# A change to a kernel

A Trainium2 kernel in Tile for eight cores. Each change is traced through the code before it is run; then its result is given, and at the end why.

## The inputs

From the reference program:

~~~python
kernel_name = 'mk_macaron_d1_jaxref_r8_36e828'
~~~

The reference program's inputs, by name, type and shape, before any split over the cores:

~~~text
L0_attn_x: bfloat16 [4, 1024, 128]
L0_attn_W_qkv: bfloat16 [128, 128]
L0_attn_W_o: bfloat16 [128, 128]
L0_ffn_ln_g: bfloat16 [128]
L0_ffn_ln_b: bfloat16 [128]
L0_ffn_router_w: bfloat16 [128, 8]
L0_ffn_eg: bfloat16 [8, 128]
L0_ffn_eb: bfloat16 [8, 128]
L0_ffn_W1: bfloat16 [8, 128, 512]
L0_ffn_b1: bfloat16 [8, 512]
L0_ffn_W2: bfloat16 [8, 128, 512]
L0_ffn_b2: bfloat16 [8, 512]
L0_ffn_Wo: bfloat16 [8, 512, 128]
L0_ffn_bo: bfloat16 [8, 128]
~~~

## The kernel

This version passes the check below.

~~~python
import concourse.bass as bass
import concourse.tile as tile
from concourse import mybir
from concourse.dve_ops import TENSOR_ADD_SAT, TENSOR_MUL_SAT
from concourse.libnrt import (
    PhysicalAddress,
    get_dma_mask_from_physical,
    logical_to_physical_core_id,
)
from concourse.kernels.custom_comms.operand import DstId, remote_transfer
A = mybir.ActivationFunctionType
OP = mybir.AluOpType
F32 = mybir.dt.float32
F32R = mybir.dt.float32r
BF = mybir.dt.bfloat16
F16 = mybir.dt.float16
EPS = 1e-5
NE = 8
G8 = [list(range(8))]
ISQ = 1.0 / 8.0**0.5
def input_shard_spec():
    return {
        "L0_attn_x": (("core_a", "core_b"), "hbm", None),
        "L0_attn_W_qkv": ("hbm", None),
    }
def send(tc, cc, sem, target, src, slot, neng, only=None):
    for arm in tc.SwitchCoreId([mybir.EngineType.Pool], n=512):
        rank = arm.logical % 8
        tgt = target(rank)
        if tgt is None:
            continue
        dst = logical_to_physical_core_id(arm.logical - rank + tgt, arm.node_id_4, trn_type="TRN2")
        pa = PhysicalAddress.from_phys(dst)
        mask = get_dma_mask_from_physical(arm.pa.phys, dst)
        engines = [e for e in range(16) if mask >> e & 1]
        engines = engines[(rank * neng) % len(engines):][:neng] if neng < len(engines) else engines
        cc.remote_dma_fused(
            [
                remote_transfer(
                    dst_ids=[DstId(rid=pa.rid, pnc=pa.pnc)],
                    dma_engine_mask=sum(1 << e for e in engines),
                    remote_sem=sem.sem,
                    src=src,
                    dst=slot(rank),
                )
            ]
        )
def kernel(tc, ins, outs):
    nc = tc.nc
    x_in, w_qkv, w_o = ins["L0_attn_x"], ins["L0_attn_W_qkv"], ins["L0_attn_W_o"]
    g_in, b_in, r_in = ins["L0_ffn_ln_g"], ins["L0_ffn_ln_b"], ins["L0_ffn_router_w"]
    eg_in, eb_in = ins["L0_ffn_eg"], ins["L0_ffn_eb"]
    w1_in, b1_in, w2_in, b2_in = ins["L0_ffn_W1"], ins["L0_ffn_b1"], ins["L0_ffn_W2"], ins["L0_ffn_b2"]
    wo_in, bo_in = ins["L0_ffn_Wo"], ins["L0_ffn_bo"]
    out = outs[0]
    with tc.sbuf_pool(name="const", bufs=1) as cp:
        def ct(shape, dt, name):
            return cp.tile(shape, dt, name=name)
        V, P, S, T, Y = nc.vector, nc.gpsimd, nc.scalar, nc.tensor, nc.sync
        DVE, POOL, PE, ACT = mybir.EngineType.DVE, mybir.EngineType.Pool, mybir.EngineType.PE, mybir.EngineType.Activation
        xb = ct([128, 4, 128], BF, "xb")
        Y.dma_start(out=xb[:], in_=x_in[0].rearrange("(p c) d -> p c d", c=4))
        gb = ct([128, 2, 128], BF, "gb")
        S.dma_start(out=gb[:, 0, :], in_=g_in[:].partition_broadcast(128))
        S.dma_start(out=gb[:, 1, :], in_=b_in[:].partition_broadcast(128))
        stage = ct([88, 128], BF, "stage")
        Y.dma_start(out=stage[64:72, :], in_=eg_in[:, :])
        Y.dma_start(out=stage[72:80, :], in_=eb_in[:, :])
        S.dma_start(out=stage[32:64, :], in_=b2_in.rearrange("e (c h) -> (e c) h", h=128))
        Y.dma_start(out=stage[0:32, :], in_=b1_in.rearrange("e (c h) -> (e c) h", h=128))
        rt = ct([128, NE], BF, "rt")
        S.dma_start(out=rt[:], in_=r_in[:, :])
        Y.dma_start(out=stage[80:88, :], in_=bo_in[:, :])
        b1row = ct([128, NE * 4, 128], BF, "b1row")
        wq = ct([64, 128], BF, "wq")
        wot = ct([128, 2, 64], BF, "wot")
        half = Y.partition_id() % 2
        Y.dma_start(out=wq[:], in_=w_qkv[:, :])
        Y.dma_start(out=wot[:, 0, :], in_=w_o[:, bass.ds(half * 64, 64)])
        Y.dma_start(out=wot[:, 1, :], in_=w_o[:, bass.ds(64 - half * 64, 64)])
        mhalf = ct([128, 4], F32, "mhalf")
        warm = ct([128, 1], F32, "warm")
        ident = ct([128, 128], F32, "ident")
        identb = ct([128, 128], BF, "identb")
        identh = ct([128, 128], F16, "identh")
        ones = ct([128, 512], BF, "ones")
        hmask = ct([128, 2], F32, "hmask")
        neg20 = ct([128, 1], F32, "neg20")
        rtf = ct([128, NE], F32, "rtf")
        x0 = ct([128, 4, 128], F32, "x0")
        x1 = ct([128, 4, 128], F32, "x1")
        x2 = ct([128, 4, 128], F32, "x2")
        b2c = ct([128, 32], F32, "b2c")
        b2r = ct([128, 32], F32, "b2r")
        ege = ct([128, 24], F32, "ege")
        wqT = ct([128, 64], BF, "wqT")
        wqp = ct([128, 2, 4, 32], BF, "wqp")
        wotT = ct([64, 2, 128], BF, "wotT")
        every = ct([128, 8, 512], BF, "every")
        va = [ct([128, 4, 8, 32], F16, f"va{hf}") for hf in range(2)]
        res = ct([128, 4, 128], BF, "res")
        gdram = {t: nc.dram_tensor("gates" + t, [NE, 4, 128], F32) for t in "12"}
        def setup_early():
            V.memset(ident[:], 0.0)
            V.memset(warm[:], 0.0)
            V.memset(mhalf[:], -0.5)
            V.memset(neg20[:], -20.0)
            S.activation(warm[:], warm[:], A.Silu)
            P.affine_select(out=ident[:], in_=ident[:], compare_op=OP.not_equal, fill=1.0, base=0, pattern=[[-1, 128]], channel_multiplier=1)
            V.memset(b1row[:], 0.0)
            S.dma_start(out=b1row[0:1], in_=b1_in.rearrange("(o e) (c h) -> o (e c) h", o=1, h=128))
            V.memset(ones[:], 1.0)
            V.tensor_copy(identb[:], ident[:])
            S.copy(x0[:], xb[:])
            S.copy(rtf[:], rt[:])
        def setup_mid(pp):
            st = pp.tile([128, 88], BF, name="st")
            T.transpose(st[:], stage[:], identb[0:88, 0:88])
            V.tensor_copy(ege[:], st[:, 64:88])
            V.tensor_copy(b2r[:], st[:, 32:64])
            V.tensor_scalar(b2c[:], st[:, 32:64], 20.0, None, op0=OP.add)
        def setup_late(pp):
            V.tensor_copy(identh[:], ident[:])
            V.memset(hmask[:], 0.0)
            for k in range(4):
                V.memset(hmask[32 * k : 32 * k + 32, k % 2 : k % 2 + 1], 1.0)
            V.memset(wqp[:], 0.0)
            t12 = pp.tile([128, 256], BF, name="st")
            T.transpose(t12[:, 0:64], wq[:], identb[0:64, 0:64])
            t3 = pp.tile([64, 2, 128], BF, name="st")
            for a in range(2):
                T.transpose(t3[:, a, :], wot[:, a, :], identb[:])
            V.tensor_copy(wqT[:], t12[:, 0:64])
            V.tensor_copy(wqp[:, :, :, 0:8].rearrange("p g k f -> p (g k) f"), wqT[:].rearrange("p (h f) -> p h f", f=8))
            V.tensor_copy(wotT[:], t3[:])
        def bn(mv, src, c, wp):
            bs = wp.tile([128, 6], F32, name=f"bs{c}")
            V.bn_stats(bs[:], src[:, c, :])
            return bs
        def stats(wp, src, tag):
            mv = wp.tile([128, 4, 2], F32, name="mv" + tag)
            bss = []
            for c in range(4):
                bss.append(bn(mv, src, c, wp))
                if c:
                    V.bn_aggr(mv[:, c - 1, :], bss[c - 1][:])
            V.bn_aggr(mv[:, 3, :], bss[3][:])
            return mv
        def rstd(wp, mv, s1, s2, tag):
            v = wp.tile([128, 4], F32, name="v" + tag)
            V.tensor_scalar(v[:], mv[:, :, 1], s1, s2, op0=OP.mult, op1=OP.add)
            r = wp.tile([128, 4], F32, name="r" + tag)
            P.tensor_tensor(r[:], v[:], mhalf[:], op=OP.pow)
            return r
        def load1(w, e, parts="21o"):
            w1, w2, wo = w
            if "2" in parts:
                P.dma_start(out=w2[:, e, :], in_=w2_in[e])
            if "1" in parts:
                P.dma_start(out=w1[:, e, :], in_=w1_in[e])
            if "o" in parts:
                P.dma_start(out=wo[:, e], in_=wo_in[e].rearrange("(c h) d -> h c d", h=128))
        def ffn(xl, xs, acc, tag, w, XD, direct, mv=None):
            first = tag == "1"
            w1, w2, wo = w
            with tc.sbuf_pool(name="f" + tag, bufs=1) as wp, tc.sbuf_pool(name="fw" + tag, bufs=3) as hp, tc.sbuf_pool(name="fy" + tag, bufs=4) as yp_:
                xeT = [wp.tile([128, 512], XD, name=f"xe{e}") for e in range(NE)]
                G = wp.tile([128, NE, 512], F32, name="G")
                accT = wp.tile([128, 512], F32, name="accT")
                gate = wp.tile([128, NE, 4], F32, name="gate")
                with tc.psum_pool(name="py" + tag, bufs=2) as py:
                    with tc.psum_pool(name="pr" + tag, bufs=1) as pp, tc.manual_schedule(engines={DVE, POOL, PE}):
                        if first:
                            setup_early()
                            load1(w, 0)
                            load1(w, 1, "21")
                        mv = stats(wp, xl, "a") if mv is None else mv
                        r = rstd(wp, mv, 1.0 + EPS, EPS * EPS, "a")
                        xf = wp.tile([128, 4, 128], F32, name="xf")
                        xc = wp.tile([128, 4, 128], F32, name="xc")
                        for c in range(4):
                            V.scalar_tensor_tensor(xc[:, c, :], xl[:, c, :], mv[:, c, 0:1], gb[:, 0, :], op0=OP.subtract, op1=OP.mult)
                        if first:
                            setup_mid(pp)
                            load1(w, 1, "o")
                            load1(w, 2, "2")
                        mv2 = wp.tile([128, 4, 2], F32, name="mvb")
                        bss = []
                        for c in range(4):
                            V.scalar_tensor_tensor(xf[:, c, :], xc[:, c, :], r[:, c : c + 1], gb[:, 1, :], op0=OP.mult, op1=OP.add)
                            if c:
                                bss.append(bn(mv2, xf, c - 1, wp))
                        bss.append(bn(mv2, xf, 3, wp))
                        for c in range(4):
                            V.bn_aggr(mv2[:, c, :], bss[c][:])
                        r2 = rstd(wp, mv2, 1.0, EPS, "b")
                        if first:
                            load1(w, 2, "1o")
                            setup_late(pp)
                        z = wp.tile([128, 4, 128], F32, name="z")
                        xT = wp.tile([128, 4, 128], F32, name="xT")
                        zT = wp.tile([128, 512], F32, name="zT")
                        xps = pp.tile([128, 512], F32, name="xps")
                        for c in range(4):
                            T.transpose(xps[:, c * 128 : c * 128 + 128], xf[:, c, :], ident[:])
                        S.copy(xT[:], xps[:].rearrange("p (c t) -> p c t", c=4))
                        def logits(c0):
                            for c in (c0, c0 + 1):
                                T.matmul(lps[:, c, :], xT[:, c, :], rtf[:], start=True, stop=True)
                        zh = [pp.tile([128, 256], F32, name=f"z{b}") for b in range(2)]
                        lps = py.tile([128, 4, NE], F32, name="yp")
                        for c in range(4):
                            if c == 0:
                                logits(0)
                            V.tensor_scalar(z[:, c, :], xf[:, c, :], mv2[:, c, 0:1], r2[:, c : c + 1], op0=OP.subtract, op1=OP.mult)
                            T.transpose(zh[c // 2][:, (c % 2) * 128 : (c % 2) * 128 + 128], z[:, c, :], ident[:])
                            if c == 3:
                                logits(2)
                        V.tensor_scalar(xeT[0][:, 0:256], zh[0][:], ege[:, 0:1], ege[:, 8:9], op0=OP.mult, op1=OP.add)
                        S.activation(xeT[0][:, 256:512], zh[1][:], A.Identity, bias=ege[:, 8:9], scale=ege[:, 0:1])
                        S.copy(zT[:, 0:256], zh[0][:])
                        S.copy(zT[:, 256:512], zh[1][:])
                        for e in range(1, NE):
                            P.tensor_scalar(xeT[e][:], zT[:], ege[:, e : e + 1], ege[:, 8 + e : 9 + e], op0=OP.mult, op1=OP.add)
                            if first and 2 <= e < 7:
                                load1(w, e + 1)
                        if first:
                            P.memset(va[0][:], 1.0)
                            P.memset(va[1][:], 1.0)
                            P.memset(every[:], 0.0)
                        lg = wp.tile([128, 4, NE], F32, name="lg")
                        V.tensor_copy(lg[:], lps[:])
                        top = wp.tile([128, 4, 8], F32, name="top")
                        for c in range(4):
                            V.max(top[:, c, :], lg[:, c, :])
                        d = wp.tile([128, 4], F32, name="d")
                        V.tensor_tensor(d[:], top[:, :, 0], top[:, :, 1], op=OP.subtract)
                        t = wp.tile([128, 4, 1], F32, name="t")
                        S.activation(t[:, :, 0], d[:], A.Tanh, scale=0.5)
                        g2 = wp.tile([128, 4, 1], F32, name="g2")
                        t2 = wp.tile([128, 4, 1], F32, name="t2")
                        a1 = wp.tile([128, 4, NE], F32, name="a1")
                        gv = gate[:].rearrange("p e c -> p c e")
                        V.tensor_tensor(a1[:], lg[:], top[:, :, 1:2].to_broadcast([128, 4, NE]), op=OP.is_ge)
                        V.tensor_tensor(gv, lg[:], top[:, :, 0:1].to_broadcast([128, 4, NE]), op=OP.is_ge)
                        V.tensor_scalar(g2[:], t[:], -0.25, 0.25, op0=OP.mult, op1=OP.add)
                        V.tensor_scalar(t2[:], t[:], 0.5, None, op0=OP.mult)
                        V.tensor_tensor(a1[:], a1[:], g2[:].to_broadcast([128, 4, NE]), op=OP.mult)
                        V.tensor_tensor(gv, gv, t2[:].to_broadcast([128, 4, NE]), op=OP.mult)
                        V.tensor_tensor(gv, gv, a1[:], op=OP.add)
                        gT = py.tile([32, 128], F32, name="yp")
                        T.transpose(gT[:], gate[:].rearrange("p e c -> p (e c)"), ident[:])
                        gS = wp.tile([32, 128], F32, name="gS")
                        V.tensor_copy(gS[:], gT[:])
                        Y.dma_start(out=gdram[tag].rearrange("e c p -> (e c) p"), in_=gS[:])
                        for e in range(NE - 1):
                            Y.dma_start(out=G[:, e], in_=gdram[tag][e].rearrange("c p -> (c p)").partition_broadcast(128))
                    with tc.psum_pool(name="ph" + tag, bufs=3) as pp:
                        bo_ = lambda e, n: ege[:, 16 + e : 17 + e].to_broadcast([128, n])
                        for e in range(NE):
                            tail = e == NE - 1
                            hs = []
                            for j in range(2):
                                p2 = pp.tile([128, 2, 512], F32, name="ph")
                                p1 = pp.tile([128, 2, 512], F32, name="ph")
                                for k in range(2):
                                    c = 2 * j + k
                                    T.matmul(p2[:, k, :], w2[:, e, c * 128 : c * 128 + 128], xeT[e][:], start=True, stop=True)
                                for k in range(2):
                                    c = 2 * j + k
                                    T.matmul(p1[:, k, :], b1row[:, e * 4 + c, :], ones[:], start=True, stop=False)
                                    T.matmul(p1[:, k, :], w1[:, e, c * 128 : c * 128 + 128], xeT[e][:], start=False, stop=True)
                                u = hp.tile([128, 2, 512], F32, name="u")
                                s = hp.tile([128, 2, 512], F32 if first else F16, name="s")
                                h = hp.tile([128, 2, 512], XD, name="h")
                                i = e * 4 + 2 * j
                                if (e, j) in direct:
                                    V.custom_op(TENSOR_ADD_SAT, out=u[:], in0=p2[:], in1=b2r[:, i : i + 2].unsqueeze(2).to_broadcast([128, 2, 512]), s0=20.0, s1=-20.0)
                                    S.activation(s[:], u[:], A.Silu)
                                    V.custom_op(TENSOR_MUL_SAT, out=h[:], in0=s[:], in1=p1[:], s0=1e4, s1=-1e4)
                                else:
                                    for k in range(2):
                                        S.activation(u[:, k, :], p2[:, k, :], A.Relu, bias=b2c[:, i + k : i + k + 1])
                                    v = hp.tile([128, 2, 512], F32 if first else F16, name="v")
                                    for q in [slice(0, 256), slice(256, 512)] if tail and j else [slice(0, 512)]:
                                        S.activation(s[:, :, q], u[:, :, q], A.Silu, bias=neg20[:])
                                        if tail and j:
                                            continue
                                        V.scalar_tensor_tensor(v[:, :, q], s[:, :, q], 20.0, p1[:, :, q], op0=OP.min, op1=OP.mult)
                                        V.tensor_scalar(h[:, :, q], v[:, :, q], 1e4, -1e4, op0=OP.min, op1=OP.max)
                                hs.append(h)
                            if tail:
                                break
                            yp = py.tile([128, 512], F32, name="yp")
                            for c in range(4):
                                T.matmul(yp[:], wo[:, e, c, :], hs[c // 2][:, c % 2, :], start=(c == 0), stop=(c == 3))
                            yc = yp_.tile([128, 512], F32, name="yc")
                            V.custom_op(TENSOR_ADD_SAT, out=yc[:], in0=yp[:], in1=bo_(e, 512), s0=1e4, s1=-1e4)
                            dst = accT if e == 0 else yc
                            with tc.manual_schedule(engines={POOL}):
                                for q in [slice(0, 256), slice(256, 512)] if e == NE - 2 else [slice(0, 512)]:
                                    P.tensor_tensor(dst[:, q], yc[:, q], G[:, e, q], op=OP.mult)
                                    if e:
                                        P.tensor_tensor(accT[:, q], accT[:, q], yc[:, q], op=OP.add)
                        e = NE - 1
                        base = [pp.tile([128, 2, 512], F32, name="ph") for _ in range(2)]
                        yps = [py.tile([128, 512], F32, name="yp") for _ in range(2)]
                        ycs = [yp_.tile([128, 512], F32, name="yc") for _ in range(2)]
                        sb = [yp_.tile([128, 256], F32, name="sb") for _ in range(2)]
                        qs = [slice(0, 256), slice(256, 512)]
                        def wo_mm(b, cs):
                            for c in cs:
                                T.matmul(yps[b][:, 0:256], wo[:, e, c, :], hs[c // 2][:, c % 2, qs[b]], start=(c == 0), stop=(c == 3))
                        def old(b):
                            for k in range(2):
                                c = 2 * b + k
                                o = base[b][:, 0, 128 * k : 128 * k + 128]
                                T.matmul(o, ident[:], xs[:, c, :], start=True, stop=False)
                                T.matmul(o, accT[:, 128 * c : 128 * c + 128], ident[:], is_transpose=True, start=False, stop=True)
                            S.copy(sb[b][:], base[b][:, 0, 0:256])
                        def new(b):
                            for k in range(2):
                                T.transpose(base[b][:, 1, 128 * k : 128 * k + 128], ycs[b][:, 128 * k : 128 * k + 128], ident[:])
                            for k in range(2):
                                c = 2 * b + k
                                V.scalar_tensor_tensor(acc[:, c, :], base[b][:, 1, 128 * k : 128 * k + 128], gate[:, e, c : c + 1], sb[b][:, 128 * k : 128 * k + 128], op0=OP.mult, op1=OP.add)
                        with tc.manual_schedule(engines={PE, DVE}):
                            for b in range(2):
                                wo_mm(b, (0, 1))
                            for q in qs:
                                V.scalar_tensor_tensor(v[:, :, q], s[:, :, q], 20.0, p1[:, :, q], op0=OP.min, op1=OP.mult)
                                V.tensor_scalar(h[:, :, q], v[:, :, q], 1e4, -1e4, op0=OP.min, op1=OP.max)
                            for b in range(2):
                                wo_mm(b, (2, 3))
                                V.custom_op(TENSOR_ADD_SAT, out=ycs[b][:, 0:256], in0=yps[b][:, 0:256], in1=bo_(e, 256), s0=1e4, s1=-1e4)
                                old(b)
                            for b in range(2):
                                new(b)
        with tc.sbuf_pool(name="wt1", bufs=1) as w1p:
            wts = [w1p.tile([128, NE, 512], F32R, name="w1"), w1p.tile([128, NE, 512], F32R, name="w2"), w1p.tile([128, NE, 4, 128], F32R, name="wo")]
            ffn(xb, x0, x1, "1", wts, F32R, {(0, 0), (3, 0)})
        with tc.sbuf_pool(name="wt2", bufs=1) as w2p:
            wtb = [w2p.tile([128, NE, 512], BF, name="w1b"), w2p.tile([128, NE, 512], BF, name="w2b"), w2p.tile([128, NE, 4, 128], BF, name="wob")]
            with tc.sbuf_pool(name="att", bufs=1) as ap, tc.sbuf_pool(name="ep", bufs=1) as ep, tc.sbuf_pool(name="fin", bufs=2) as fp:
                n1 = ap.tile([128, 4, 128], F16, name="n1")
                nT = ap.tile([128, 512], F16, name="nT")
                nTo = ap.tile([128, 512], F16, name="nTo")
                S.activation(warm[:], x1[:, 0, 0:1], A.Exp, scale=0.0)
                with tc.psum_pool(name="pn", bufs=1) as pp, tc.manual_schedule(engines={DVE}):
                    mv = stats(ap, x1, "q")
                    r = rstd(ap, mv, 1.0, EPS, "q")
                    nmr = ap.tile([128, 4], F32, name="nmr")
                    for c in (0, 2):
                        V.tensor_scalar(n1[:, c, :], x1[:, c, :], mv[:, c, 0:1], r[:, c : c + 1], op0=OP.subtract, op1=OP.mult)
                        if c == 0:
                            V.scalar_tensor_tensor(nmr[:], mv[:, :, 0], -1.0, r[:], op0=OP.mult, op1=OP.mult)
                    for c in (1, 3):
                        S.activation(n1[:, c, :], x1[:, c, :], A.Identity, bias=nmr[:, c : c + 1], scale=r[:, c : c + 1])
                    for b in range(2):
                        nps = pp.tile([128, 256], F16, name=f"n{b}")
                        for c in range(2):
                            T.transpose(nps[:, c * 128 : c * 128 + 128], n1[:, 2 * b + c, :], identh[:])
                        if b:
                            S.copy(nT[:, 256:512], nps[:])
                        else:
                            V.tensor_copy(nT[:, 0:256], nps[:])
                with tc.collective(replica_groups=G8, shared_outs=[nTo[:]], sems=1, alternate_barrier_sems=True) as cc:
                    send(tc, cc, cc.sems[0], lambda r: r ^ 1, nT[:], lambda r: nTo[:], 16)
                    cc.wait_inc(cc.sems[0], 16, acquire=[nTo[:]])
                qT = [[ap.tile([128, 512], F16, name=f"qT{g}{hf}") for hf in range(2)] for g in range(2)]
                qz = [[ap.tile([128, 2, 512], F16, name=f"qz{g}{hf}") for hf in range(2)] for g in range(2)]
                at = ap.tile([128, 2, 4, 64], F16, name="at")
                ato = ap.tile([128, 4, 64], F16, name="ato")
                with tc.psum_pool(name="pS", bufs=2) as pS, tc.psum_pool(name="pT", bufs=1) as pT, tc.psum_pool(name="pO", bufs=1) as pO:
                    def project_q0():
                        w = wqp[:, 0].rearrange("p k f -> p (k f)")
                        for b in range(2):
                            q = slice(256 * b, 256 * b + 256)
                            qp = pO.tile([128, 512], F32, name=f"O{b}")
                            T.matmul(qp[:, 0:256], w, nT[:, q], start=True, stop=True)
                            if b:
                                S.copy(qT[0][0][:, q], qp[:, 0:256])
                            else:
                                V.tensor_copy(qT[0][0][:, q], qp[:, 0:256])
                        for q in (slice(0, 128), slice(128, 512)):
                            for par in range(2):
                                V.tensor_scalar(qz[0][0][:, par, q], qT[0][0][:, q], hmask[:, par : par + 1], None, op0=OP.mult)
                    def project_q(hf, nt, g):
                        qp = pO.tile([128, 512], F32, name="O0")
                        nc.tensor.matmul(qp[:], wqp[:, g].rearrange("p k f -> p (k f)"), nt[:], start=True, stop=True)
                        nc.vector.tensor_copy(qT[g][hf][:], qp[:])
                        for par in range(2):
                            nc.vector.tensor_scalar(qz[g][hf][:, par, :], qT[g][hf][:], hmask[:, par : par + 1], None, op0=OP.mult)
                    def project_v(hf, nt):
                        vp = pO.tile([128, 4, 64], F32, name="O1")
                        for c in range(4):
                            nc.tensor.matmul(vp[:, c, :], nt[:, c * 128 : c * 128 + 128], wqT[:], start=True, stop=True)
                        nc.vector.tensor_copy(va[hf][:, :, :, 0:8], vp[:].rearrange("p c (h f) -> p c h f", f=8))
                    def unit(g, E, i, lo, hi, kp):
                        hj = lo // 512
                        S = pS.tile([128, 2, 512], F32, name="S")
                        for k in range(2):
                            nc.tensor.matmul(
                                S[:, k, 0 : hi - lo],
                                qz[g][i // 4][64 * k : 64 * k + 64, kp, 128 * (i % 4) : 128 * (i % 4) + 128],
                                qT[g][hj][64 * k : 64 * k + 64, lo - 512 * hj : hi - 512 * hj],
                                start=True,
                                stop=True,
                                tile_position=(64 * k, 0),
                            )
                        nc.scalar.activation(E[i // 2][hj][:, i % 2, kp::2, lo - 512 * hj : hi - 512 * hj], S[:, :, 0 : hi - lo], A.Exp, scale=ISQ)
                    def flip(E, i, hj):
                        js = [jj for jj in range(4 * hj, 4 * hj + 4) if jj > i]
                        T = pT.tile([128, 2, 16, 64], BF, name="T")
                        for b in range(4 * len(js)):
                            jj, k = js[b // 4], b % 4
                            for r in range(2):
                                nc.tensor.transpose(
                                    T[:, r, b, :],
                                    E[i // 2][hj][64 * r : 64 * r + 64, i % 2, k, 128 * (jj % 4) : 128 * (jj % 4) + 128],
                                    identb[64 * r : 64 * r + 64, 64 * r : 64 * r + 64],
                                    tile_position=(64 * r, 0),
                                )
                        for jp in sorted({jj // 2 for jj in js}):
                            sub = [jj for jj in js if jj // 2 == jp]
                            b0, nb, p0 = 4 * js.index(sub[0]), 4 * len(sub), sub[0] % 2
                            nc.vector.tensor_copy(
                                E[jp][i // 4][:, p0:2, :, 128 * (i % 4) : 128 * (i % 4) + 128].rearrange("p j k (r q) -> p (j k) r q", r=2),
                                T[:, :, b0 : b0 + nb, :].rearrange("p r b q -> p b r q"),
                            )
                    def av(g, E, O, i, nh, first, last):
                        for k in range(4):
                            nc.tensor.matmul(
                                O[32 * k : 32 * k + 32, :],
                                va[i // 4][:, i % 4, 4 * g + k, :],
                                E[i // 2][nh][:, i % 2, k, :],
                                start=first,
                                stop=last,
                                tile_position=(0, 32 * k),
                                skip_group_check=True,
                            )
                    def finish1(g, O):
                        Os = fp.tile([128, 512], F32, name="Os")
                        nc.vector.tensor_copy(Os[:], O[:])
                        return Os
                    def finish2(g, Os, nh):
                        D = pO.tile([128, 4, 4, 32], F32, name=f"O{nh}")
                        for c in range(4):
                            nc.tensor.transpose(D[:, c].rearrange("p k f -> p (k f)"), Os[:, 128 * c : 128 * c + 128], ident[:])
                        rc = fp.tile([128, 4, 4, 1], F32, name="rc")
                        nc.vector.reciprocal(rc[:], D[:, :, :, 8:9])
                        nc.vector.tensor_tensor(
                            at[:, nh, :, 32 * g : 32 * g + 32].rearrange("p c (k f) -> p c k f", f=8),
                            D[:, :, :, 0:8],
                            rc[:].to_broadcast([128, 4, 4, 8]),
                            op=OP.mult,
                        )
                    HI = range(4, 8)
                    TA = [(i, 128 * i, 512) for i in range(4)]
                    TB = [(i, 512, 1024) for i in range(4)]
                    TC = [(i, 128 * i, 1024) for i in HI]
                    Es, Os_ = {}, {}
                    def tiles(g):
                        if g not in Es:
                            Es[g] = [[ep.tile([128, 2, 4, 512], BF, name=f"E{i}_{h}") for h in range(2)] for i in range(4)]
                            Os_[g] = [None, None]
                        return Es[g]
                    def do_av(g, i, nh, first, last):
                        if first:
                            Os_[g][nh] = pO.tile([128, 512], F32, name=f"O{nh}")
                        av(g, Es[g], Os_[g][nh], i, nh, first, last)
                        if last:
                            Os_[g][nh] = finish1(g, Os_[g][nh])
                    def do_f2(g, nh):
                        finish2(g, Os_[g][nh], nh)
                        if (g, nh) == (1, 1):
                            with tc.collective(replica_groups=G8, shared_outs=[ato[:]], sems=1, alternate_barrier_sems=True) as cc:
                                send(tc, cc, cc.sems[0], lambda r: r ^ 1, at[:, 1].rearrange("p c f -> p (c f)"), lambda r: ato[:].rearrange("p c f -> p (c f)"), 16)
                                cc.wait_inc(cc.sems[0], 16, acquire=[ato[:]])
                    order = [(0, s, "A") for s in TA] + [(0, s, "B") for s in TB] + [(0, s, "C") for s in TC]
                    order += [(1, s, "B") for s in TB] + [(1, s, "C") for s in TC] + [(1, s, "A") for s in TA]
                    left = {(g, nh): 8 for g in range(2) for nh in range(2)}
                    avq, f2q = [], []
                    def push(n, g, i, nh):
                        k = left[g, nh]
                        left[g, nh] -= 1
                        avq.append((n, g, i, nh, k == 8, k == 1))
                    def avstep(n, m):
                        while m and avq and avq[0][0] <= n:
                            _, g, i, nh, first, last = avq.pop(0)
                            while first and any(f[2] == nh for f in f2q):
                                do_f2(*f2q.pop(0)[1:])
                            do_av(g, i, nh, first, last)
                            if last:
                                f2q.append((n + 1, g, nh))
                            m -= 1
                    def f2step(n):
                        while f2q and f2q[0][0] <= n:
                            do_f2(*f2q.pop(0)[1:])
                    proj = {0: (project_v, 0, nT), 1: (project_q, 1, nTo, 0), 2: (project_v, 1, nTo), 3: (project_q, 0, nT, 1), 4: (project_q, 1, nTo, 1)}
                    with tc.manual_schedule(engines={PE, DVE, ACT}):
                        project_q0()
                        flips = []
                        for n, (g, (i, lo, hi), kind) in enumerate(order):
                            E = tiles(g)
                            unit(g, E, i, lo, hi, 0)
                            unit(g, E, i, lo, hi, 1)
                            f2step(n)
                            avstep(n, 2)
                            while flips:
                                flip(*flips.pop(0))
                            if n == 6:
                                for b, wb in enumerate(wtb):
                                    V.tensor_copy(wb[:].rearrange("p e h -> p (e h)" if b < 2 else "p e c d -> p (e c d)")[:, 0:1], E[0][0][:, 0, 0, 0:1])
                                Y.dma_start(out=wtb[1][:], in_=w2_in.rearrange("e d h -> d e h"))
                                Y.dma_start(out=wtb[0][:], in_=w1_in.rearrange("e d h -> d e h"))
                                for e in range(NE):
                                    Y.dma_start(out=wtb[2][:, e], in_=wo_in[e].rearrange("(c h) d -> h c d", h=128))
                            if n in proj:
                                proj[n][0](*proj[n][1:])
                            if hi // 128 > i + 1:
                                flips.append((E, i, lo // 512))
                            push(max(n + 1, 5), g, i, 0 if kind == "A" else 1)
                            if kind == "B" and i == 3:
                                for m in HI:
                                    push(n + 2, g, m, 0)
                        n = len(order)
                        for f in flips:
                            flip(*f)
                        g, i, nh = avq.pop()[1:4]
                        avstep(n + 9, 99)
                        av(g, Es[g], Os_[g][nh], i, nh, False, True)
                        Ol, Os = Os_[g][nh], fp.tile([128, 512], F32, name="Os")
                        oT = pT.tile([64, 8, 256], F16, name="T")
                        for c in range(4):
                            T.transpose(oT[:, c, 0:128], ato[:, c, :], identh[:])
                        aTo = ap.tile([64, 4, 128], F16, name="aTo")
                        S.copy(aTo[:], oT[:, 0:4, 0:128])
                        op = [pS.tile([128, 2, 512], F32, name="S") for _ in range(2)]
                        for c in range(4):
                            T.matmul(op[c // 2][:, c % 2, 0:128], aTo[:, c, :], wotT[:, 1, :], start=True, stop=False)
                        D = pT.tile([128, 2, 512], F32, name="T")
                        aT = ap.tile([64, 4, 128], F16, name="aT")
                        for b in range(2):
                            V.tensor_copy(Os[:, 256 * b : 256 * b + 256], Ol[:, 256 * b : 256 * b + 256])
                            for c in range(2):
                                T.transpose(D[:, b, 128 * c : 128 * c + 128], Os[:, 256 * b + 128 * c : 256 * b + 128 * c + 128], ident[:])
                        tps = []
                        for b in range(2):
                            Db = D[:, b, 0:256].rearrange("p (c k f) -> p c k f", c=2, k=4)
                            rc = fp.tile([128, 2, 4, 1], F32, name=f"rc{b}")
                            V.reciprocal(rc[:], Db[:, :, :, 8:9])
                            V.tensor_tensor(
                                at[:, nh, 2 * b : 2 * b + 2, 32 * g : 32 * g + 32].rearrange("p c (k f) -> p c k f", f=8),
                                Db[:, :, :, 0:8],
                                rc[:].to_broadcast([128, 2, 4, 8]),
                                op=OP.mult,
                            )
                            tp = pO.tile([64, 2, 128], F16, name=f"O{1 - b}")
                            tps.append(tp)
                            for c in range(2):
                                T.transpose(tp[:, c, :], at[:, nh, 2 * b + c, :], identh[:])
                        for b in range(2):
                            if b:
                                S.copy(aT[:, 2:4], tps[b][:])
                            else:
                                V.tensor_copy(aT[:, 0:2], tps[b][:])
                            for c in (2 * b, 2 * b + 1):
                                T.matmul(op[b][:, c % 2, 0:128], aT[:, c, :], wotT[:, 0, :], start=False, stop=True)
                        for c in range(4):
                            V.tensor_tensor(x2[:, c, :], op[c // 2][:, c % 2, 0:128], x1[:, c, :], op=OP.add)
                            if c == 0:
                                S.activation(warm[:], x2[:, 0, 0:1], A.Silu)
            ffn(x2, x2, res, "2", wtb, F16, {(0, 0), (2, 0), (4, 0), (6, 0)})
        with tc.collective(replica_groups=G8, shared_outs=[every[:]], sems=2, alternate_barrier_sems=True) as cc:
            for b in range(2):
                sem = cc.sems[b]
                for arm in tc.SwitchCoreId([mybir.EngineType.Pool], n=512):
                    rank = arm.logical % 8
                    dst = logical_to_physical_core_id(arm.logical - rank, arm.node_id_4, trn_type="TRN2")
                    pa = PhysicalAddress.from_phys(dst)
                    mask = get_dma_mask_from_physical(arm.pa.phys, dst)
                    engines = [e for e in range(16) if mask >> e & 1][:8]
                    cc.remote_dma_fused(
                        [
                            remote_transfer(
                                dst_ids=[DstId(rid=pa.rid, pnc=pa.pnc)],
                                dma_engine_mask=sum(1 << e for e in engines),
                                remote_sem=sem.sem,
                                src=res[:, 2 * b : 2 * b + 2].rearrange("p c d -> p (c d)"),
                                dst=every[:, rank, 256 * b : 256 * b + 256],
                            )
                        ]
                    )
            for arm in tc.SwitchCoreId([mybir.EngineType.Pool], n=512):
                if arm.logical % 8 == 0:
                    for b in range(2):
                        cc.wait_inc(cc.sems[b], 64, acquire=[every[:, :, 256 * b : 256 * b + 256]])
        for b in range(2):
            nc.sync.dma_start(out=out.rearrange("b (h p c) d -> p (b h) (c d)", h=2, p=128)[:, :, 256 * b : 256 * b + 256], in_=every[:, :, 256 * b : 256 * b + 256])
~~~

## The check

Each version is built for the chip and then run in the instruction-level simulator with its race detector on. The run must end, and the outputs must be finite and agree with the reference within bounds. A version can fail by a data race, a semaphore race, a deadlock, NaN or inf, wrong values, a read of memory that it has not written, or a refusal by the build. The simulator fills memory that was never written with NaN and refuses most reads of bytes that still belong to an earlier tile. Tile gives a tile its slot at its first write; tiles of one tag take their slots in the order in which the code first writes them, while other ready work may be reordered; a deadlock over slots is found when the kernel is built.

## Change 1, to the kernel above

~~~diff
--- before.py
+++ after.py
@@ -18,6 +18,7 @@
 NE = 8
 G8 = [list(range(8))]
 ISQ = 1.0 / 8.0**0.5
+SMAX = 60.0
 def input_shard_spec():
     return {
         "L0_attn_x": (("core_a", "core_b"), "hbm", None),
@@ -471,9 +472,56 @@
                         av(g, Es[g], Os_[g][nh], i, nh, first, last)
                         if last:
                             Os_[g][nh] = finish1(g, Os_[g][nh])
+                    flag = ap.tile([1, 2], mybir.dt.int32, name="flag")
+                    atF = ap.tile([128, 2, 4, 64], F16, name="atF")
+                    okm = ap.tile([128, 4, 64], mybir.dt.uint8, name="okm")
+                    cond = {}
+                    def check_range():
+                        sq = ap.tile([128, 2, 32, 8], F32, name="sq")
+                        P.memset(atF[:], 0.0)
+                        for hf in range(2):
+                            vv = va[hf][:, :, :, 0:8].rearrange("p c h f -> p (c h) f")
+                            P.tensor_tensor(sq[:, hf], vv, vv, op=OP.mult)
+                        nrm = ap.tile([128, 64], F32, name="nrm")
+                        V.tensor_reduce(nrm[:], sq[:].rearrange("p a c f -> p (a c) f"), axis=mybir.AxisListType.X, op=OP.add)
+                        top1 = ap.tile([128, 1], F32, name="top1")
+                        V.tensor_reduce(top1[:], nrm[:], axis=mybir.AxisListType.X, op=OP.max)
+                        bad = ap.tile([128, 1], BF, name="bad")
+                        V.tensor_scalar(bad[:], top1[:], ISQ, SMAX, op0=OP.mult, op1=OP.is_gt)
+                        cnt = pT.tile([128, 2, 512], F32, name="T")
+                        T.matmul(cnt[:, 0, 0:1], ones[:, 0:128], bad[:], start=True, stop=True)
+                        V.tensor_copy(flag[:, 0:1], cnt[0:1, 0, 0:1])
+                        V.tensor_copy(okm[:].rearrange("p c f -> p (c f)"), cnt[:, 0, 0:1].to_broadcast([128, 256]))
+                        cond["bad"] = nc.values_load(flag[0:1, 0:1], min_val=0, max_val=128)
+                    def exact_attention():
+                        for nh in range(2):
+                            for c in range(4):
+                                for h in range(8):
+                                    g, k = h // 4, h % 4
+                                    rows = slice(32 * k, 32 * k + 32)
+                                    S_ = pS.tile([128, 2, 512], F32, name="S")
+                                    for hf in range(2):
+                                        T.matmul(S_[:, hf], qT[g][nh][rows, 128 * c : 128 * c + 128], qT[g][hf][rows, :], start=True, stop=True, tile_position=(32 * k, 0))
+                                    mx = fp.tile([128, 2], F32, name="mx")
+                                    V.tensor_reduce(mx[:, 0:1], S_[:].rearrange("p a t -> p (a t)"), axis=mybir.AxisListType.X, op=OP.max)
+                                    V.tensor_scalar(mx[:, 1:2], mx[:, 0:1], -ISQ, None, op0=OP.mult)
+                                    ex = fp.tile([128, 8, 128], BF, name="ex")
+                                    S.activation(ex[:].rearrange("p a t -> p (a t)"), S_[:].rearrange("p a t -> p (a t)"), A.Exp, scale=ISQ, bias=mx[:, 1:2])
+                                    T_ = pT.tile([128, 16, 128], BF, name="T")
+                                    for j in range(8):
+                                        T.transpose(T_[:, j, :], ex[:, j, :], identb[:])
+                                    eT = fp.tile([128, 8, 128], BF, name="eT")
+                                    V.tensor_copy(eT[:], T_[:, 0:8, :])
+                                    o_ = pT.tile([128, 2, 512], F32, name="T")
+                                    for j in range(8):
+                                        T.matmul(o_[:, 0, 0:32], eT[:, j, :], va[j // 4][:, j % 4, h, :], start=(j == 0), stop=(j == 7))
+                                    V.reciprocal(mx[:, 0:1], o_[:, 0, 8:9])
+                                    V.tensor_scalar((atF if nh == 0 else at)[:, nh, c, 8 * h : 8 * h + 8], o_[:, 0, 0:8], mx[:, 0:1], None, op0=OP.mult)
                     def do_f2(g, nh):
                         finish2(g, Os_[g][nh], nh)
                         if (g, nh) == (1, 1):
+                            with tc.If(cond["bad"] > 0):
+                                exact_attention()
                             with tc.collective(replica_groups=G8, shared_outs=[ato[:]], sems=1, alternate_barrier_sems=True) as cc:
                                 send(tc, cc, cc.sems[0], lambda r: r ^ 1, at[:, 1].rearrange("p c f -> p (c f)"), lambda r: ato[:].rearrange("p c f -> p (c f)"), 16)
                                 cc.wait_inc(cc.sems[0], 16, acquire=[ato[:]])
@@ -516,6 +564,8 @@
                                 Y.dma_start(out=wtb[0][:], in_=w1_in.rearrange("e d h -> d e h"))
                                 for e in range(NE):
                                     Y.dma_start(out=wtb[2][:, e], in_=wo_in[e].rearrange("(c h) d -> h c d", h=128))
+                            if n == 7:
+                                check_range()
                             if n in proj:
                                 proj[n][0](*proj[n][1:])
                             if hi // 128 > i + 1:
@@ -556,6 +606,7 @@
                                 rc[:].to_broadcast([128, 2, 4, 8]),
                                 op=OP.mult,
                             )
+                            V.copy_predicated(at[:, nh, 2 * b : 2 * b + 2], okm[:, 0:2], atF[:, nh, 2 * b : 2 * b + 2])
                             tp = pO.tile([64, 2, 128], F16, name=f"O{1 - b}")
                             tps.append(tp)
                             for c in range(2):
~~~

### Trace

1. The hunks, in order.
 - Hunk 1 adds `SMAX = 60.0`, a host constant.
 - Hunk 2 adds `flag`, `atF`, `okm`, `sq`, `nrm`, `top1`, `bad` in `ap`, and the functions `check_range` and `exact_attention` (tags "T" in `pT`, "S" in `pS`, new tags `mx`, `ex`, `eT` in `fp`).
 - Inside `do_f2`, for (1, 1), it adds `with tc.If(cond["bad"] > 0)` before the send of `at[:, 1]`.
 - Hunk 3 calls `check_range()` at n == 7.
 - Hunk 4 adds `V.copy_predicated` from `atF` into `at` in the tail, before the transposes into `tp`.

2. Hunk 1: the value is used only as an immediate in `V.tensor_scalar(bad[:], top1[:], ISQ, SMAX, op0=OP.mult, op1=OP.is_gt)`. It needs no memory.

3. Are the inputs of `check_range` written by n = 7? It reads `va[hf][:, :, :, 0:8]`. `proj` runs `project_v` for half 0 at n = 0 and half 1 at n = 2, each with a copy covering all c, h and f of columns 0:8. The new reads follow in code order, so Tile gives Pool its waits on those DVE writes. `vv` is legal as a view: h steps 32 over 8 heads, which is the c step of 256. It has 32 groups of 8, and `sq[:, hf]` is [128, 32, 8]. Both halves write `sq`, then `nrm` gets 64 sums and `top1` one maximum, all F32.

4. Are Pool and PSUM kept apart? Pool only touches `atF`, `va` and `sq`, all SBUF. The Trainium skill's PSUM page bars GpSimd from PSUM, and no Pool line here names a PSUM tile. DVE and PE alone touch `cnt`.

5. The `cnt` shapes: `ones[:, 0:128]` is stationary [128, 128], `bad` is moving [128, 1], so `cnt[:, 0, 0:1]` holds the count on every partition. `start=True` overwrites, and both DVE copies read only that column. `flag[:, 0:1]` is int32 on one partition; its second column is never read. `okm` gets 256 bytes per partition, all of them written.

6. PSUM space: `cnt`, 2*512*4 = 4096 B, and `T_`, 16*128*2 = 4096 B, equal the old "T" tile, 2*16*64*2 = 4096 B. So `pT` stays at 2 banks, with `pS` 2*2 = 4 and `pO` 2: eight in all. No bank is added.

7. Could the single "T" slot block? At n = 7 the earlier flips are emitted by `while flips` before `check_range`. Their DVE copies are thus already in order when PE writes `cnt`. Flips appended in trip 7 run at n = 8, after both reads of `cnt`. PE waits on `bad` (DVE), DVE on `sq` (Pool), Pool on `va[1]` from trip 2. None of these points forward, so no cycle forms. Pool's earlier receipt of `nTo` already precedes `project_v(1, nTo)`.

8. Is `cond["bad"]` set before it is used? `order` has 12 entries for g = 0 and 12 for g = 1. The (1, 1) output needs all eight of its pushes from g = 1, whose first trip is n = 12. `check_range` ran at 7, so the key exists when `do_f2(1, 1)` is traced. `values_load` reads `flag[0:1, 0:1]`, written one line earlier. How the builder distributes that load over engines inside `manual_schedule` is not printed.

9. The If body, first trip (nh = 0, c = 0, h = 0): `S_` is 2 banks; each matmul fills [128, 512] F32, exactly one bank. Rows 0:32 hold head 0 in 8 rows and zeros from `wqp` in 24. At h = 3, rows 96:128 with `tile_position=(96, 0)` match a start partition the tensor page of the Trainium skill allows. The middle trip h = 4 takes g = 1, k = 0; the last trip is nh = 1, c = 3, h = 7. All four `qT[g][hf]` exist by n = 4.

10. Do different row tiles meet in one bank, the case that page on PSUM warns of? Successive heads write successive "S" tiles, two slots of two banks. A slot comes back only after `tensor_reduce` and `S.activation` have read it, so the write at h = 2 into h = 0's banks waits for its readers. Within a head both matmuls use one row tile and separate banks.

11. Rest of the body: `ex` is 1024 BF; eight transposes fill `T_[:, 0:8]`, whose copy precedes `o_` in the same single slot. `eT` is BF against F16 `va`, the type pair `av` already multiplies. Eight matmuls accumulate [128, 32] with start at j = 0 and stop at j = 7. Column 8 is a row sum, since `va` was filled with 1.0. Names: `S` and `T` here are the outer engines, as the function assigns only `S_` and `T_`.

12. Could a slot needed inside the If be released only after it? The two "S" tiles of the current `unit` have their Exp emitted before `f2step`. The "T" tile of the last flip has its copies emitted one trip earlier. `O0` may carry an open accumulation, but the body never touches `pO`. No release lies beyond the block.

13. Is the branch taken, and do later reads survive if it is not? The inputs are not printed; layer-normalised rows with weights of ordinary scale would give a scaled square norm far under 60. Untaken, `at[:, 1]` holds `finish2`'s values, and the collective reads those. Taken, DVE overwrites `at[:, 1]` before the send in code order. Either route has the slice written.

14. Hunk 4: the last queue entry is (1, 3, nh = 0), because g = 1 ends with kind A. The mask `okm[:, 0:2]` is [128, 2, 64], and so are both `at` and `atF` slices for b = 0 and 1. `atF` was memset entirely, so no NaN is read. With a count of zero the mask is zero and `at` is unchanged. All SBUF operands start at partition 0, which satisfies the same-quadrant rule for VectorE. It sits between the multiply and the transposes on tracked tiles.

15. Space: `ap` grows by about 1024 + 256 + 2048 + 256 and small tiles; `fp` by two slots each of 2048 B `ex` and `eT`. That is near 12 KiB. The chief residents are `ep` 64 KiB, `wt2` 24 KiB, constants near 34 KiB and `att` near 19 KiB, well under 208 KiB.

16. Weighing: the riskiest new access is the conditional rewrite of `at[:, 1]` just before the remote send. It is closed by the order of the If ahead of `send(...)` on a tracked tile. What remains open is builder acceptance of `values_load` and `tc.If` within a manual schedule, and of the uint8 mask; no printed line refuses either. The forecast is a pass, with a build refusal as the main alternative.

Verdict before the run: it passes the check (chance of passing: 66 in 100).

### Result

The version passed the check.

## Why change 1 passed

A near version read memory that it had not written, or went out of bounds:

~~~text
concourse.bass_interp.WorkerFailure: Worker process crashed during simulation: 6 (exit code 1), 7 (exit code 1), 8 (exit code 1)
Worker 6 raised RuntimeError: Attempt to read data for sbuf tensor atF_1346 (id: 174) accessed memory that's potentially conflicting with
- wo_145 (line 341, id: 37)
(The other workers' errors are in this exception's `raised`, and on stderr.)
~~~

From that version to this one:

~~~diff
--- before.py
+++ after.py
@@ -479,4 +479,5 @@
                     def check_range():
                         sq = ap.tile([128, 2, 32, 8], F32, name="sq")
+                        P.memset(atF[:], 0.0)
                         for hf in range(2):
                             vv = va[hf][:, :, :, 0:8].rearrange("p c h f -> p (c h) f")
~~~

The easiest break was `V.copy_predicated(at[:, nh, 2 * b : 2 * b + 2], okm[:, 0:2], atF[:, nh, 2 * b : 2 * b + 2])`, which runs whether or not `tc.If(cond["bad"] > 0)` is taken. In `exact_attention` the only writes to `atF` stand under that If, so a path that skips it leaves `atF` with no data of its own.

`P.memset(atF[:], 0.0)` in `check_range` closes this. It is called once, unconditionally, at `n == 7`, and covers all 2 * 4 * 64 elements per partition before the tail, where `nh` is 0.

The near version lacks only that line. Its message says a read of `atF_1346` met bytes "potentially conflicting with" `wo_145`, likely the `wo` weight tile of the closed `wt1` pool. The copy is the only printed reader of `atF`, so it is the read refused. A zero mask does not spare the source: the message shows the simulator checks the read itself.

The rule comes from the checker's stated behaviour, a refusal of bytes that still belong to an earlier tile, and from the message. The inputs and the flag's value are not printed, but on worker 6 of the near version the branch was not taken: a taken branch writes all of `atF[:, 0]`, the half that the copy reads, so the read would not have been refused.

On a chip. No chip run of this version is shown, and a pass in the simulator leaves that open.

The trace in hindsight. Step 14 decided it: "`atF` was memset entirely" names the line the near version lacks, though it speaks of NaN where the message shows bytes of `wo_145`. Step 16 calls the rewrite of `at[:, 1]` the riskiest new access; the run of the near version points to the predicated read of `atF` instead. Three side remarks are false, none of them decisive. Step 7 gives Pool a receipt of `nTo`, but `cc.wait_inc` here only declares the count and holds no engine; it is the later reads of `nTo` that wait. Step 8 puts the write of `flag` one line before `values_load`, but the copy into `okm` stands between them. Step 12 puts the last flip one trip before the If; the If is traced at n = 21, trip 20 emits no flip, and the last one came in trip 19. Recounted: eight PSUM banks, 12 entries per group, 1024 B for `atF`, about 12 KiB of growth. The result settles the open doubts about `values_load`, `tc.If` in the manual schedule and the uint8 mask as far as the build and simulator go. Step 13 guessed the branch outcome from inputs not printed, and step 8 left the distribution of the load open.

To carry over. When a tile is filled only inside a runtime branch and read after it by a predicated copy, check that an unconditional write covers the whole region read, since a zero mask does not excuse the source read in the simulator.
